# A change to a kernel

A Trainium2 kernel in raw Bass. Each change is traced through the code before it is run; then its result is given, and at the end why.

## The inputs

From the reference program:

~~~python
kernel_name = 'mk_vit_tower_d1_tok_img1024_r4_5c4c7e'
~~~

The reference program's inputs, by name, type and shape:

~~~text
x: float32 [64, 3, 224, 224]
L0_tok_W: float32 [768, 256]
L0_attn_Wq_down: float32 [256, 1024]
L0_attn_Wk_down: float32 [256, 1024]
L0_attn_Wv_down: float32 [256, 1024]
L0_attn_Wq_up_c: float32 [64, 8]
L0_attn_Wq_up_e: float32 [64, 8]
L0_attn_Wk_up_c: float32 [64, 8]
L0_attn_Wk_up_e: float32 [64, 8]
L0_attn_Wv_up: float32 [64, 16]
L0_attn_Wc: float32 [256, 256]
L0_ffn_w1: float32 [1024, 256]
L0_ffn_b1: float32 [1024]
L0_ffn_w2: float32 [256, 1024]
L0_ffn_b2: float32 [256]
~~~

## The kernel

This version passes the check below. Parts that the changes do not touch are left out, as marked.

~~~python
import math
import numpy as np
import concourse.bass as bass
from concourse import mybir
from contextlib import ExitStack
FP32 = mybir.dt.float32
FP32R = mybir.dt.float32r
BF16 = mybir.dt.bfloat16
ALU = mybir.AluOpType
ACT = mybir.ActivationFunctionType
AX = mybir.AxisListType
IMAGES, CHANNELS, SIDE, PATCH = 64, 3, 224, 16
T = (SIDE // PATCH) ** 2
F = CHANNELS * PATCH * PATCH
D = 256
HEADS, LATENT, DH = 16, 64, 16
DR = DH // 2
HID = 1024
THETA, EPS = 10000.0, 1e-5
P = 128
PER = 2
CHUNKS = IMAGES // PER
N = PER * T
Q = T // 2
TILES = N // Q
KF, KD, KH = F // P, D // P, HID // P
KEYS = (P, T - P)
COMBOS = ((0, 0), (1, 0), (2, 0), (0, 1), (1, 1), (0, 2))
ROWS = len(COMBOS) * DH
# ... lines 30 to 35 stand in the diff
        def sb(name, shape, dt=FP32):
            return ctx.enter_context(nc.sbuf_tensor(name, shape, dt))
        tok_hi, tok_lo = sb("tok_hi", [P, KF, D], FP32R), sb("tok_lo", [P, KF, D], FP32R)
        wqk_hi, wqk_lo = sb("wqk_hi", [P, KD, 2 * D], FP32R), sb("wqk_lo", [P, KD, 2 * D], FP32R)
        wv_hi, wv_lo = sb("wv_hi", [P, KD, D], FP32R), sb("wv_lo", [P, KD, D], FP32R)
        wc_hi, wc_lo = sb("wc_hi", [P, KD, D], FP32R), sb("wc_lo", [P, KD, D], FP32R)
        sign1 = sb("sign1", [P, KD, HID], FP32R)
        sign2 = sb("sign2", [P, KH, D], FP32R)
        alpha1, b1 = sb("alpha1", [P, KH]), sb("b1", [P, KH])
# ... lines 45 to 51 left out
def prepare_weights(nc, w):
    with ExitStack() as ctx:
        def sb(name, shape, dt=FP32):
            return ctx.enter_context(nc.sbuf_tensor(name, shape, dt))
        def sem(name):
            return ctx.enter_context(nc.semaphore(name))
        tok = sb("tok_raw", [P, KF, D])
# ... lines 59 to 67 left out
        mean2 = ctx.enter_context(nc.psum_tensor("mean2", [Q, D], FP32))
# ... lines 69 to 140 left out
class Event:
    def __init__(self, ctx, nc, name, per):
        self.sem, self.per = ctx.enter_context(nc.semaphore(name)), per
    def count(self, chunk, k):
        return chunk * self.per + k
    def all(self, chunk):
        return (chunk + 1) * self.per
def there(chunk):
    return not isinstance(chunk, int) or chunk >= 0
def known(eng, value):
    return value if isinstance(value, int) else eng.to_reg(value)
def run_chunks(nc, ctx, sb, w):
    DMA = 16
    def event(name, per):
# ... lines 155 to 161 stand in the diff
    rstd = [sb(f"rstd{i}", [Q, TILES]) for i in range(2)]
    xn = [sb(f"xn{i}", [Q, TILES, D]) for i in range(2)]
    xn_hi = [sb(f"xn_hi{i}", [P, KD, N], FP32R) for i in range(2)]
    xn_lo = [sb(f"xn_lo{i}", [P, KD, N], FP32R) for i in range(2)]
    qk = sb("qk", [P, 4, N])
    turned = sb("turned", [P, 2, N])
    part = [sb(f"part{i}", [P, 4, N], BF16) for i in range(3)]
    q_stack = sb("q_stack", [ROWS + GUARD, HEADS, N], BF16)
    k_stack = sb("k_stack", [ROWS + GUARD, HEADS, N], BF16)
# ... lines 171 to 186 stand in the diff
    score = [bank("score0"), bank("score1")]
    far = [bank("far0"), bank("far1")]
# ... lines 189 to 197 stand in the diff
    rstd_done = [event(f"rstd_done{i}", 1) for i in range(2)]
    xn_done = [event(f"xn_done{i}", 1) for i in range(2)]
    turn_done = [event(f"turn_done{i}", KD) for i in range(2)]
    xn_hi_done = [event(f"xn_hi_done{i}", KD) for i in range(2)]
    xn_lo_done = [event(f"xn_lo_done{i}", KD) for i in range(2)]
    qk_mm_done, qk_ready = event("qk_mm_done", 4), event("qk_ready", 4)
# ... lines 204 to 208 left out
    v_mm_done, v_ready = event("v_mm_done", PER), event("v_ready", PER * 2)
# ... lines 210 to 213 left out
    G = QUADS * PER
    far_done, near_done = event("far_done", 2 * G), event("near_done", G)
    exp_far, exp_near = event("exp_far", 2 * G), event("exp_near", G)
    masked_done, pv_done, o_ready = event("masked_done", 2 * G), event("pv_done", G), event("o_ready", QUADS)
    y_loaded = event("y_loaded", 16 * DMA)
    recip_done, y_done, y_hi_done, y_lo_done = (event("recip_done", 1), event("y_done", 1),
                                                event("y_hi_done", 1), event("y_lo_done", KD))
    proj_done, h1_ready, h1_biased = event("proj_done", 2), event("h1_ready", 2), event("h1_biased", 1)
    up_done, gelu_done, g_hi_done, g_lo_even, g_lo_odd = (event("up_done", KH), event("gelu_done", KH),
                                                          event("g_hi_done", KH), event("g_lo_even", KH // 2),
                                                          event("g_lo_odd", KH // 2))
    down_done, scaled_done, out_ready, out_stored = (event("down_done", 2), event("scaled_done", 2),
                                                     event("out_ready", 2), event("out_stored", DMA))
    const_done = event("const_done", 1)
    CONSTS = 5
    def seen(x):
        return x.bitcast(FP32)
    block = ctx.enter_context(nc.Block())
    @block.sync
    def _(sp):
        def load_x(m, prev):
            src = w["x_in"][m] if isinstance(m, int) else w["x_in"][bass.ds(sp.snap(m), 1)].rearrange("a p k n -> (a p) k n")
            value0 = known(sp, x_hi_done.all(prev)) if there(prev) else 0
            value1 = known(sp, x_lo_done.all(prev)) if there(prev) else 0
            sp.wait_ge(const_done.sem, CONSTS)
            if there(prev):
                sp.wait_ge(x_hi_done.sem, value0)
            if there(prev):
                sp.wait_ge(x_lo_done.sem, value1)
            sp.dma_start(x_raw[:, :, :], src).then_inc(x_loaded.sem, 16)
        def load_guard(c):
            for r in range(GUARD):
                value = known(sp, guard_split.count(c, r + 1))
                sp.wait_ge(const_done.sem, CONSTS)
# ... lines 248 to 262 stand in the diff
                    sp.dma_start(den[rows, :, :], o_sums[32 * j + DH:32 * j + 2 * DH, odd:QUADS:2, :]).then_inc(y_loaded.sem, 16)
                    sp.dma_start(y[rows, :, :], o_sums[32 * j:32 * j + DH, odd:QUADS:2, :]).then_inc(y_loaded.sem, 16)
        def load_stack(n, c):
            value0 = known(sp, far_done.all(c)) if there(c) else 0
            value1 = known(sp, near_done.all(c)) if there(c) else 0
# ... lines 268 to 283 left out
        def store(b):
            dst = (w["y_out"][b] if isinstance(b, int) else w["y_out"][bass.ds(sp.snap(b), 1)].rearrange("a t p d -> (a t) p d"))
# ... lines 286 to 325 stand in the diff
        def turn_ffn(b, front):
# ... lines 327 to 345 stand in the diff
        def project_qk(n, m):
            if m == 0:
                pe.wait_ge(xn_hi_done[0].sem, xn_hi_done[0].all(n))
                pe.wait_ge(xn_lo_done[0].sem, xn_lo_done[0].all(n))
            if m >= 2:
                pe.wait_ge(qk_ready.sem, qk_ready.count(n, m - 1))
            steps = [(k, a, b) for k in range(KD) for a, b in ((w["wqk_hi"], xn_hi[0]), (w["wqk_lo"], xn_hi[0]), (w["wqk_hi"], xn_lo[0]))]
            for i, (k, a, b) in enumerate(steps):
# ... lines 354 to 361 stand in the diff
                for i, (k, a, b) in enumerate(steps):
                    mm = pe.matmul(dense[image][0:keys, kt * D:(kt + 1) * D], a[:, k, at:at + keys], b[:, k, :],
                                   start=(i == 0), stop=(i == len(steps) - 1))
            mm.then_inc(v_mm_done.sem, 1)
        def scores(c, f):
            image, r = divmod(f, 12)
            if f == 0:
# ... lines 369 to 374 stand in the diff
                if there(c - 1):
                    pe.wait_ge(max_done.sem, max_done.all(c - 1))
# ... lines 377 to 400 left out
        def scores_t(c, i):
            quad, image = divmod(i, PER)
            at = image * T
# ... lines 404 to 424 stand in the diff
                               q_stack[:, h, at + P:at + T], start=True, stop=True)
            mm.then_inc(near_done.sem, 1)
        def weigh(c, i):
            quad, image = divmod(i, PER)
            bank = value_banks[quad % 2]
            if i == 0:
                pe.wait_ge(v_ready.sem, v_ready.all(c))
                pe.wait_ge(guard_rest_done.sem, guard_rest_done.all(c))
            if quad >= 2:
                pe.wait_ge(o_ready.sem, o_ready.count(c, quad - 1))
# ... lines 435 to 450 stand in the diff
            for t in (2 * u, 2 * u + 1):
                for i, (k, a, v) in enumerate(steps):
# ... lines 453 to 469 stand in the diff
            pe.wait_ge(gelu_done.sem, gelu_done.count(b, KH - 1 + u))
            for t in (2 * u, 2 * u + 1):
                for m in range(KH):
                    if t == 0:
                        pe.wait_ge(g_hi_done.sem, g_hi_done.count(b, m + 1))
                        lo = g_lo_odd if m % 2 else g_lo_even
                        pe.wait_ge(lo.sem, lo.count(b, m // 2 + 1))
                    for a in (g_hi, g_lo):
# ... lines 478 to 542 stand in the diff
            act.wait_ge(x_loaded.sem, x_loaded.all(m))
            if there(m - 1):
                act.wait_ge(tok_done.sem, tok_done.all(m - 1))
            for half in range(2):
                at = slice(half * KF // 2, (half + 1) * KF // 2)
# ... lines 548 to 557 stand in the diff
                    act.wait_ge(qk_mm_done.sem, qk_mm_done.all(n - 1))
# ... lines 559 to 566 left out
        def keep_qk(n, m):
            act.wait_ge(qk_mm_done.sem, qk_mm_done.count(n, m + 1))
            if m == 0:
                if there(n - 1):
                    act.wait_ge(part2_done.sem, part2_done.all(n - 1))
            act.copy(qk[:, m, :], dense[m % 2][:, 0:N]).then_inc(qk_ready.sem, 1)
        def keep_v(n, image):
            act.wait_ge(v_mm_done.sem, v_mm_done.count(n, image + 1))
            if there(n - 1):
                act.wait_ge(pv_done.sem, pv_done.all(n - 1))
            for kt, keys in enumerate(KEYS):
# ... lines 578 to 659 stand in the diff
        def moments_of(i, n, h):
            for t in range(TILES):
# ... lines 662 to 670 left out
            dve.tensor_scalar(shifted[i][:, :], moments[i][:, :, 1], EPS, None, ALU.add).then_inc(shifted_done[i].sem, 1)
        def normalise(i, n, h):
# ... lines 673 to 678 stand in the diff
            ins.then_inc(xn_done[i].sem, 1)
        def split_turned(i, n):
            for k in range(KD):
# ... lines 682 to 698 stand in the diff
            if f == 0:
# ... lines 700 to 722 left out
        def swap(n, side):
            ready = known(dve, qk_ready.count(n, 2 * side + 2))
            summed = known(dve, rope_done.all(n - 1)) if side == 0 and there(n - 1) else None
            dve.wait_ge(const_done.sem, CONSTS)
            dve.wait_ge(qk_ready.sem, ready)
            if summed is not None:
                dve.wait_ge(rope_done.sem, summed)
            dve.stream_shuffle(turned[:, side, :], qk[:, 2 * side + 1, :], SWAP).then_inc(swapped_done.sem, 1)
# ... lines 731 to 734 left out
        def split_qk(n, side):
# ... lines 736 to 740 left out
            dve.tensor_copy(part[0][:, at, :], qk[:, at, :]).then_inc(part0_done.sem, 1)
            dve.wait_ge(part0_done.sem, part0_done.count(n, side + 1))
            dve.tensor_tensor(qk[:, at, :], qk[:, at, :], part[0][:, at, :], ALU.subtract).then_inc(rest_done.sem, 1)
            dve.wait_ge(rest_done.sem, rest_done.count(n, side + 1))
# ... lines 745 to 756 stand in the diff
            dve.wait_ge(recip_done.sem, recip_done.all(c))
            dve.tensor_tensor(y[:, :, :], y[:, :, :], den[:, :, :], ALU.mult).then_inc(y_done.sem, 1)
        def split_g(b):
            for m in range(KH):
                dve.wait_ge(gelu_done.sem, gelu_done.count(b, m + 1))
# ... lines 762 to 823 stand in the diff
        dve.memset(values[:, :, 1, :, :], 0.0).then_inc(const_done.sem, 1)
        dve.memset(e_near[:, :, :, :], 0.0).then_inc(const_done.sem, 1)
        dve.memset(values[:, :, 0, :, DH:2 * DH], 1.0).then_inc(const_done.sem, 1)
        dve.wait_ge(const_done.sem, const_done.count(0, 2))
        dve.memset(values[0:KEYS[1], :, 1, :, DH:2 * DH], 1.0).then_inc(const_done.sem, 1)
        dve.wait_ge(h_ready.sem, h_ready.all(0))
        moments_of(0, 0, h_new)
        normalise(0, 0, h_new)
        split_turned(0, 0)
        for side in range(2):
# ... lines 834 to 846 stand in the diff
            pool.wait_ge(shifted_done[i].sem, shifted_done[i].all(n))
            if there(n - 1):
                pool.wait_ge(xn_done[i].sem, xn_done[i].all(n - 1))
            pool.tensor_tensor(rstd[i][:, :], shifted[i][:, :], w["minus_half"][:, :], ALU.pow).then_inc(rstd_done[i].sem, 1)
        def bias(b):
            pool.wait_ge(xn_done[1].sem, xn_done[1].all(b))
            pool.tensor_tensor(h1[:, :, :], h1[:, :, :], w["b2"][:, :].unsqueeze(1).to_broadcast([Q, TILES, D]),
                               ALU.add).then_inc(h1_biased.sem, 1)
        def split_x(m, half):
            pool.wait_ge(x_hi_done.sem, x_hi_done.count(m, half + 1))
            if there(m - 1):
                pool.wait_ge(tok_done.sem, tok_done.all(m - 1))
            at = slice(half * KF // 2, (half + 1) * KF // 2)
            pool.tensor_tensor(x_lo[:, at, :], x_raw[:, at, :], seen(x_hi[:, at, :]), ALU.subtract).then_inc(x_lo_done.sem, 1)
        def times_tables(n, side):
            pool.wait_ge(swapped_done.sem, swapped_done.count(n, side + 1))
            pool.tensor_tensor(qk[:, 2 * side + 1, :], qk[:, 2 * side + 1, :], w["cos"][:, :], ALU.mult).then_inc(cos_done.sem, 1)
            pool.tensor_tensor(turned[:, side, :], turned[:, side, :], w["sin"][:, :], ALU.mult).then_inc(sin_done.sem, 1)
        def mask(c, i):
# ... lines 866 to 884 stand in the diff
                pool.tensor_tensor(y_lo[:, k, :], y[:, k, :], seen(y_hi[:, k, :]), ALU.subtract).then_inc(y_lo_done.sem, 1)
        def finish(b):
            pool.wait_ge(h1_biased.sem, h1_biased.all(b))
# ... lines 888 to 916 stand in the diff
        split_x(0, 1)
        power(0, 0)
        split_x(1, 0)
# ... lines 920 to 932 stand in the diff
    a = {k: np.asarray(v) for k, v in inputs.items()}
    side = SIDE // PATCH
    x = a["x"].reshape(IMAGES, CHANNELS, side, PATCH, side, PATCH).transpose(0, 1, 3, 5, 2, 4).reshape(IMAGES, T, F)
# ... lines 936 to 961 left out
~~~

## The check

Each version is built for the chip and then run in the instruction-level simulator with its race detector on. The run must end, and the outputs must be finite and agree with the reference within bounds. A version can fail by a data race, a semaphore race, a deadlock, NaN or inf, wrong values, a read of memory that it has not written, or a refusal by the build. The simulator fills memory that was never written with NaN and refuses most reads of bytes that still belong to an earlier tile.

## Change 1, to the kernel above

~~~diff
--- before.py
+++ after.py
@@ -30,6 +30,8 @@
 GUARD = 3
 QUADS = HEADS // 4
 MASKED = -1e30
+E_SLOTS = 3
+G_SLOTS = 4
 def vit_layer(nc, x_in, tok_in, down_in, up_in, wc_in, w1t_in, w1_in, b1_in, w2t_in, b2_in,
               cos_in, sin_in, mask_in, ident_in, y_out):
     with ExitStack() as ctx:
@@ -155,7 +157,8 @@
         return Event(ctx, nc, name, per)
     x_raw = sb("x_raw", [P, KF, N])
     x_hi, x_lo = sb("x_hi", [P, KF, N], FP32R), sb("x_lo", [P, KF, N], FP32R)
-    h_new, h_old = sb("h_new", [Q, TILES, D]), sb("h_old", [Q, TILES, D])
+    h_new, h_next, h_now, h1 = (sb("h_new", [Q, TILES, D]), sb("h_next", [Q, TILES, D]),
+                                sb("h_now", [Q, TILES, D]), sb("h1", [Q, TILES, D]))
     stats = [sb(f"stats{i}", [Q, TILES, 6]) for i in range(2)]
     moments = [sb(f"moments{i}", [Q, TILES, 2]) for i in range(2)]
     shifted = [sb(f"shifted{i}", [Q, TILES]) for i in range(2)]
@@ -171,16 +174,14 @@
     negmax = sb("negmax", [Q, HEADS, TILES])
     guard = sb("guard", [HEADS * TILES, GUARD, Q], BF16)
     guard_rest = sb("guard_rest", [HEADS * TILES, Q])
-    e_far = sb("e_far", [P, 2, 4, T])
-    e_near = sb("e_near", [P, 2, 4, KEYS[1]])
+    e_far = sb("e_far", [P, E_SLOTS, 4, T])
+    e_near = sb("e_near", [P, E_SLOTS, 4, KEYS[1]])
     values = sb("values", [P, PER, 2, HEADS, 2 * DH])
     o_sums = sb("o_sums", [P, QUADS, N])
-    y, den = sb("y", [P, KD, N]), sb("den", [P, KD, N])
     y_hi, y_lo = sb("y_hi", [P, KD, N], FP32R), sb("y_lo", [P, KD, N], FP32R)
-    h1 = sb("h1", [Q, TILES, D])
-    g = sb("g", [P, 2, N])
+    g = sb("g", [P, G_SLOTS, N])
+    den, y = g[:, 0:KD, :], g[:, KD:2 * KD, :]
     g_hi, g_lo = sb("g_hi", [P, KH, N], FP32R), sb("g_lo", [P, KH, N], FP32R)
-    out = sb("out_sb", [Q, TILES, D])
     def bank(name):
         return ctx.enter_context(nc.psum_tensor(name, [P, 512], FP32))
     dense = [bank("dense0"), bank("dense1")]
@@ -189,9 +190,13 @@
     near = bank("near")
     value_bank = bank("value_bank")
     value_banks = [value_bank, score[0]]
+    far_banks = [far[0], far[1], score[1]]
+    token_banks = [dense[0], near]
+    up_banks = [far[0], far[1], dense[0], dense[1]]
     x_loaded = event("x_loaded", DMA)
     x_hi_done, x_lo_done = event("x_hi_done", 2), event("x_lo_done", 2)
-    tok_done, h_ready, h_moved = event("tok_done", 2), event("h_ready", 2), event("h_moved", 1)
+    tok_done, h_ready = event("tok_done", 2), event("h_ready", 2)
+    in_next, in_now, in_h1 = event("in_next", 1), event("in_now", 1), event("in_h1", 1)
     stats_done = [event(f"stats_done{i}", TILES) for i in range(2)]
     moments_done = [event(f"moments_done{i}", TILES) for i in range(2)]
     shifted_done = [event(f"shifted_done{i}", 1) for i in range(2)]
@@ -248,15 +253,16 @@
                 sp.wait_ge(guard_split.sem, value)
                 sp.dma_start(q_stack[ROWS + r:ROWS + r + 1, :, :], guard[:, r, :]).then_inc(guard_loaded.sem, 16)
         def load_y(c):
-            value0 = known(sp, y_hi_done.all(c - 1)) if there(c - 1) else 0
-            value1 = known(sp, y_lo_done.all(c - 1)) if there(c - 1) else 0
-            value2 = known(sp, o_ready.all(c))
+            hi_split = known(sp, g_hi_done.all(c - 1)) if there(c - 1) else 0
+            even_split = known(sp, g_lo_even.all(c - 1)) if there(c - 1) else 0
+            odd_split = known(sp, g_lo_odd.all(c - 1)) if there(c - 1) else 0
+            summed = known(sp, o_ready.all(c))
             sp.wait_ge(const_done.sem, CONSTS)
             if there(c - 1):
-                sp.wait_ge(y_hi_done.sem, value0)
-            if there(c - 1):
-                sp.wait_ge(y_lo_done.sem, value1)
-            sp.wait_ge(o_ready.sem, value2)
+                sp.wait_ge(g_hi_done.sem, hi_split)
+                sp.wait_ge(g_lo_even.sem, even_split)
+                sp.wait_ge(g_lo_odd.sem, odd_split)
+            sp.wait_ge(o_ready.sem, summed)
             for odd in range(2):
                 for j in range(4):
                     rows = slice(odd * 64 + j * DH, odd * 64 + (j + 1) * DH)
@@ -286,40 +292,47 @@
             value = known(sp, out_ready.all(b))
             sp.wait_ge(const_done.sem, CONSTS)
             sp.wait_ge(out_ready.sem, value)
-            sp.dma_start(dst.rearrange("t p d -> p t d"), out[:, :, :]).then_inc(out_stored.sem, 16)
-        def body(c, attend=True, front=True, ffn=True, prefetch=True):
+            sp.dma_start(dst.rearrange("t p d -> p t d"), h1[:, :, :]).then_inc(out_stored.sem, 16)
+        def body(c, attend=True, front=True, tok=True, prefetch=True, ffn=True):
             if prefetch:
-                load_x(c + 2, c + 1)
+                load_x(c + 3, c + 2)
             if attend:
                 load_guard(c)
-                load_y(c)
             if front:
                 load_stack(c + 1, c)
+            if attend:
+                load_y(c)
             if ffn:
                 store(c - 1)
         load_x(0, -1)
         load_x(1, 0)
+        load_x(2, 1)
         load_stack(0, -1)
         body(0, ffn=False)
         body(1)
-        with sp.Fori(2, CHUNKS - 2) as c:
+        with sp.Fori(2, CHUNKS - 3) as c:
             body(c)
-        body(CHUNKS - 2, prefetch=False)
-        body(CHUNKS - 1, prefetch=False, front=False)
-        body(CHUNKS, prefetch=False, front=False, attend=False)
-        sp.wait_ge(out_stored.sem, out_stored.all(CHUNKS - 1))
+        body(CHUNKS - 3, prefetch=False)
+        body(CHUNKS - 2, prefetch=False, tok=False)
+        body(CHUNKS - 1, prefetch=False, tok=False, front=False)
+        body(CHUNKS, prefetch=False, tok=False, front=False, attend=False)
     @block.tensor
     def _(pe):
         def tokens(n, piece):
             t, half = divmod(piece, 2)
-            u = t // 2
             if piece == 0:
                 pe.wait_ge(x_hi_done.sem, x_hi_done.all(n))
                 pe.wait_ge(x_lo_done.sem, x_lo_done.all(n))
+                if there(n - 1):
+                    pe.wait_ge(qk_ready.sem, qk_ready.count(n - 1, 3))
+            if piece == 4 and there(n - 2):
+                pe.wait_ge(exp_near.sem, exp_near.all(n - 2))
+            if piece == 4 and there(n - 1) and not there(n - 2):
+                pe.wait_ge(h_ready.sem, h_ready.all(n - 1))
             steps = [(k, a, b) for k in range(KF) for a, b in ((x_hi, w["tok_hi"]), (x_lo, w["tok_hi"]), (x_hi, w["tok_lo"]))]
             for i in range(9 * half, 9 * half + 9):
                 k, a, b = steps[i]
-                mm = pe.matmul(dense[u][0:Q, (t % 2) * D:(t % 2 + 1) * D], a[:, k, t * Q:(t + 1) * Q], b[:, k, :],
+                mm = pe.matmul(token_banks[t // 2][0:Q, (t % 2) * D:(t % 2 + 1) * D], a[:, k, t * Q:(t + 1) * Q], b[:, k, :],
                                start=(i == 0), stop=(i == len(steps) - 1))
             if piece % 4 == 3:
                 mm.then_inc(tok_done.sem, 1)
@@ -327,19 +340,21 @@
             pe.wait_ge(xn_done[1].sem, xn_done[1].all(b))
             for k in range(KD):
                 if front:
-                    pe.wait_ge(h_ready.sem, h_ready.count(b + 2, k + 1))
+                    pe.wait_ge(v_ready.sem, v_ready.count(b + 2, 2 * (k + 1)))
                 else:
                     pe.wait_ge(h1_ready.sem, h1_ready.count(b, k + 1))
                 for t in range(TILES):
                     mm = pe.transpose(dense[k][:, t * Q:(t + 1) * Q], xn[1][:, t, k * P:(k + 1) * P], w["ident"][:, :])
                 mm.then_inc(turn_done[1].sem, 1)
-        def turn_front(n, ffn):
+        def turn_front(n):
             pe.wait_ge(xn_done[0].sem, xn_done[0].all(n))
+            if not isinstance(n, int) or n > 2:
+                pe.wait_ge(scaled_done.sem, scaled_done.all(n - 3))
+            elif n > 0:
+                pe.wait_ge(v_ready.sem, v_ready.all(n - 1))
+            else:
+                pe.wait_ge(h_ready.sem, h_ready.all(0))
             for k in range(KD):
-                if ffn:
-                    pe.wait_ge(xn_lo_done[1].sem, xn_lo_done[1].count(n - 2, k + 1))
-                else:
-                    pe.wait_ge(h_ready.sem, h_ready.count(n, k + 1))
                 for t in range(TILES):
                     mm = pe.transpose(dense[k][:, t * Q:(t + 1) * Q], xn[0][:, t, k * P:(k + 1) * P], w["ident"][:, :])
                 mm.then_inc(turn_done[0].sem, 1)
@@ -354,8 +369,13 @@
                 mm = pe.matmul(dense[m % 2][:, 0:N], a[:, k, m * P:(m + 1) * P], b[:, k, :],
                                start=(i == 0), stop=(i == len(steps) - 1))
             mm.then_inc(qk_mm_done.sem, 1)
-        def project_v(n, image):
-            pe.wait_ge(qk_ready.sem, qk_ready.count(n, image + 3))
+        def project_v(n, image, ffn):
+            if ffn:
+                pe.wait_ge(h1_ready.sem, h1_ready.count(n - 2, image + 1))
+            elif image == 0:
+                pe.wait_ge(h_ready.sem, h_ready.count(n + 1, 1))
+            else:
+                pe.wait_ge(qk_ready.sem, qk_ready.count(n, 4))
             steps = [(k, a, b) for k in range(KD) for a, b in ((xn_hi[0], w["wv_hi"]), (xn_lo[0], w["wv_hi"]), (xn_hi[0], w["wv_lo"]))]
             for kt, keys in enumerate(KEYS):
                 at = image * T + kt * P
@@ -369,6 +389,7 @@
                 pe.wait_ge(stack_loaded.sem, stack_loaded.all(c))
                 if there(c - 1):
                     pe.wait_ge(o_ready.sem, o_ready.all(c - 1))
+                    pe.wait_ge(exp_far.sem, exp_far.all(c - 1))
             if f >= 2:
                 pe.wait_ge(max_done.sem, max_done.count(c, f - 1))
             else:
@@ -404,21 +425,18 @@
             if i == 0:
                 pe.wait_ge(guard_loaded.sem, guard_loaded.all(c))
             for pair in range(2):
-                if i > 0:
-                    pe.wait_ge(exp_far.sem, exp_far.count(c, 2 * i + pair - 1))
-                else:
-                    if there(c - 1):
-                        pe.wait_ge(exp_far.sem, exp_far.all(c - 1))
+                unit = 2 * i + pair
+                if unit >= 3:
+                    pe.wait_ge(exp_far.sem, exp_far.count(c, unit - 2))
                 for j in range(2):
                     h = 4 * quad + 2 * pair + j
-                    mm = pe.matmul(far[pair][:, j * T:(j + 1) * T], k_stack[:, h, at:at + P], q_stack[:, h, at:at + T],
+                    mm = pe.matmul(far_banks[unit % 3][:, j * T:(j + 1) * T], k_stack[:, h, at:at + P], q_stack[:, h, at:at + T],
                                    start=True, stop=True)
                 mm.then_inc(far_done.sem, 1)
             if i > 0:
                 pe.wait_ge(exp_near.sem, exp_near.count(c, i))
             else:
-                if there(c - 1):
-                    pe.wait_ge(exp_near.sem, exp_near.all(c - 1))
+                pe.wait_ge(h_ready.sem, h_ready.all(min(c + 1, CHUNKS - 1) if isinstance(c, int) else c + 1))
             for j in range(4):
                 h = 4 * quad + j
                 mm = pe.matmul(near[0:KEYS[1], j * KEYS[1]:(j + 1) * KEYS[1]], k_stack[:, h, at + P:at + T],
@@ -435,16 +453,19 @@
             pe.wait_ge(masked_done.sem, masked_done.count(c, 2 * i + 2))
             for j in range(4):
                 pe.matmul(bank[32 * j:32 * j + 32, image * T:(image + 1) * T], values[:, image, 0, 4 * quad + j, :],
-                          e_far[:, i % 2, j, :], start=True, stop=False, skip_group_check=True)
+                          e_far[:, i % E_SLOTS, j, :], start=True, stop=False, skip_group_check=True)
             for j in range(4):
                 mm = pe.matmul(bank[32 * j:32 * j + 32, image * T + P:(image + 1) * T], values[:, image, 1, 4 * quad + j, :],
-                               e_near[:, i % 2, j, :], start=False, stop=True, skip_group_check=True)
+                               e_near[:, i % E_SLOTS, j, :], start=False, stop=True, skip_group_check=True)
             mm.then_inc(pv_done.sem, 1)
-        def project_out(b, u):
+        def project_out(b, u, front, tok):
+            if tok and u == 0:
+                pe.wait_ge(h_ready.sem, h_ready.count(b + 3, 1))
+            elif front:
+                pe.wait_ge(qk_ready.sem, qk_ready.count(b + 2, 3 + u))
+            elif there(b - 1):
+                pe.wait_ge(scaled_done.sem, scaled_done.count(b - 1, u + 1))
             if u == 0:
-                if there(b - 1):
-                    pe.wait_ge(scaled_done.sem, scaled_done.all(b - 1))
-                pe.wait_ge(v_ready.sem, v_ready.all(min(b + 1, CHUNKS - 1) if isinstance(b, int) else b + 1))
                 pe.wait_ge(y_hi_done.sem, y_hi_done.all(b))
                 pe.wait_ge(y_lo_done.sem, y_lo_done.all(b))
             steps = [(k, a, v) for k in range(KD) for a, v in ((y_hi, w["wc_hi"]), (y_lo, w["wc_hi"]), (y_hi, w["wc_lo"]))]
@@ -453,17 +474,16 @@
                     mm = pe.matmul(dense[u][0:Q, (t % 2) * D:(t % 2 + 1) * D], a[:, k, t * Q:(t + 1) * Q], v[:, k, :],
                                    start=(i == 0), stop=(i == len(steps) - 1))
             mm.then_inc(proj_done.sem, 1)
-        def ffn_up(b, m, front):
-            if m >= 2:
-                pe.wait_ge(gelu_done.sem, gelu_done.count(b, m - 1))
-            elif front:
-                pe.wait_ge(v_ready.sem, v_ready.count(b + 2, 2 * (m + 1)))
+        def ffn_up(b, m):
+            if m >= 4:
+                pe.wait_ge(gelu_done.sem, gelu_done.count(b, m - 3))
             if m == 0:
                 pe.wait_ge(xn_hi_done[1].sem, xn_hi_done[1].all(b))
                 pe.wait_ge(xn_lo_done[1].sem, xn_lo_done[1].all(b))
+                pe.wait_ge(exp_far.sem, exp_far.all(min(b + 1, CHUNKS - 1) if isinstance(b, int) else b + 1))
             steps = [(k, v) for k in range(KD) for v in (xn_hi[1], xn_lo[1])]
             for i, (k, v) in enumerate(steps):
-                mm = pe.matmul(dense[m % 2][:, 0:N], w["sign1"][:, k, m * P:(m + 1) * P], v[:, k, :],
+                mm = pe.matmul(up_banks[m % 4][:, 0:N], w["sign1"][:, k, m * P:(m + 1) * P], v[:, k, :],
                                start=(i == 0), stop=(i == len(steps) - 1))
             mm.then_inc(up_done.sem, 1)
         def ffn_down(b, u):
@@ -478,65 +498,63 @@
                         mm = pe.matmul(dense[u][0:Q, (t % 2) * D:(t % 2 + 1) * D], a[:, m, t * Q:(t + 1) * Q], w["sign2"][:, m, :],
                                        start=(m == 0 and a is g_hi), stop=(m == KH - 1 and a is g_lo))
             mm.then_inc(down_done.sem, 1)
-        def body(c, attend=True, front=True, ffn=True, prefetch=True):
-            n, b = c + 1, c - 1
-            if ffn:
-                project_out(b, 0)
-                project_out(b, 1)
-            piece = 0
+        def body(c, attend=True, front=True, tok=True, prefetch=True, ffn=True):
+            n, m, b = c + 1, c + 2, c - 1
             if attend:
                 for f in range(FILLS):
                     scores(c, f)
-                    if front and f % 2 and piece < 8:
-                        if piece % 4 == 0:
-                            if ffn:
-                                pe.wait_ge(h1_ready.sem, h1_ready.count(b, piece // 4 + 1))
-                            else:
-                                pe.wait_ge(v_ready.sem, v_ready.count(c, 2 * (piece // 4 + 1)))
-                        tokens(n, piece)
-                        piece += 1
+                    if front and f == 3:
+                        turn_front(n)
+                    if front and f in (7, 10, 13, 16):
+                        project_qk(n, (f - 7) // 3)
                 turn_max(c)
-            if ffn:
-                turn_ffn(b, front)
-            if front:
-                turn_front(n, ffn)
-                project_qk(n, 0)
-                project_qk(n, 1)
+            if tok:
+                for piece in range(4):
+                    tokens(m, piece)
             if attend:
                 for i in range(G):
+                    if i >= E_SLOTS:
+                        weigh(c, i - E_SLOTS)
                     scores_t(c, i)
-                    if front and i == 1:
-                        project_qk(n, 2)
-                    if front and i == 3:
-                        project_qk(n, 3)
-                    if front and i == 5:
-                        project_v(n, 0)
-                    if front and i == 7:
-                        project_v(n, 1)
-                    if i >= 2:
-                        weigh(c, i - 2)
-                weigh(c, G - 2)
-                weigh(c, G - 1)
-            if ffn:
-                for m in range(KH):
-                    ffn_up(b, m, front)
+                    if ffn and i == 5:
+                        project_out(b, 0, front, tok)
+                        project_out(b, 1, front, tok)
+                for i in range(G - E_SLOTS, G):
+                    weigh(c, i)
+            elif ffn:
+                project_out(b, 0, front, tok)
+                project_out(b, 1, front, tok)
+            if front:
+                project_v(n, 0, ffn)
+                project_v(n, 1, ffn)
+            if ffn:
+                turn_ffn(b, front)
+            if tok:
+                for piece in range(4, 8):
+                    tokens(m, piece)
+            if ffn:
+                for k in range(KH):
+                    ffn_up(b, k)
                 ffn_down(b, 0)
                 ffn_down(b, 1)
         pe.wait_ge(const_done.sem, const_done.count(0, CONSTS))
         for piece in range(8):
             tokens(0, piece)
-        turn_front(0, False)
-        for m in range(4):
-            project_qk(0, m)
-        for image in range(PER):
-            project_v(0, image)
+        turn_front(0)
+        for k in range(4):
+            project_qk(0, k)
+        for piece in range(8):
+            tokens(1, piece)
+        project_v(0, 0, False)
+        project_v(0, 1, False)
         body(0, ffn=False)
         body(1)
-        with pe.Fori(2, CHUNKS - 2) as c:
+        with pe.Fori(2, CHUNKS - 3) as c:
             body(c)
-        body(CHUNKS - 2, prefetch=False)
-        body(CHUNKS - 1, prefetch=False, front=False)
-        body(CHUNKS, prefetch=False, front=False, attend=False)
+        body(CHUNKS - 3, prefetch=False)
+        body(CHUNKS - 2, prefetch=False, tok=False)
+        body(CHUNKS - 1, prefetch=False, tok=False, front=False)
+        body(CHUNKS, prefetch=False, tok=False, front=False, attend=False)
     @block.scalar
     def _(act):
         def split_x(m):
@@ -548,10 +566,26 @@
                 act.copy(x_hi[:, at, :], x_raw[:, at, :]).then_inc(x_hi_done.sem, 1)
         def keep_h(n, u):
             act.wait_ge(tok_done.sem, tok_done.count(n, u + 1))
-            if u == 0:
-                if there(n - 1):
-                    act.wait_ge(h_moved.sem, h_moved.all(n - 1))
-            act.copy(h_new[:, 2 * u:2 * u + 2, :].rearrange("q t d -> q (t d)"), dense[u][0:Q, 0:2 * D]).then_inc(h_ready.sem, 1)
+            if u == 0 and there(n - 1):
+                act.wait_ge(xn_done[0].sem, xn_done[0].all(n - 1))
+                act.wait_ge(in_next.sem, in_next.all(n - 1))
+            act.copy(h_new[:, 2 * u:2 * u + 2, :].rearrange("q t d -> q (t d)"),
+                     token_banks[u][0:Q, 0:2 * D]).then_inc(h_ready.sem, 1)
+        def move_to_next(n):
+            act.wait_ge(h_ready.sem, h_ready.all(n))
+            if there(n - 1):
+                act.wait_ge(in_now.sem, in_now.all(n - 1))
+            act.copy(h_next[:, :, :], h_new[:, :, :]).then_inc(in_next.sem, 1)
+        def move_to_now(c):
+            act.wait_ge(in_next.sem, in_next.all(c))
+            if there(c - 1):
+                act.wait_ge(in_h1.sem, in_h1.all(c - 1))
+            act.copy(h_now[:, :, :], h_next[:, :, :]).then_inc(in_now.sem, 1)
+        def move_to_h1(b):
+            act.wait_ge(in_now.sem, in_now.all(b))
+            if there(b - 1):
+                act.wait_ge(out_stored.sem, out_stored.all(b - 1))
+            act.copy(h1[:, :, :], h_now[:, :, :]).then_inc(in_h1.sem, 1)
         def split_turned(i, n):
             if i == 0:
                 if there(n - 1):
@@ -578,82 +612,98 @@
                 act.copy(values[0:keys, image, kt, :, 0:DH],
                          dense[image][0:keys, kt * D:(kt + 1) * D].rearrange("k (h d) -> k h d", h=HEADS)).then_inc(v_ready.sem, 1)
         def exps(c, i):
-            if i >= 2:
-                act.wait_ge(pv_done.sem, pv_done.count(c, i - 1))
-            else:
-                if there(c - 1):
-                    act.wait_ge(pv_done.sem, pv_done.all(c - 1))
+            if i >= E_SLOTS:
+                act.wait_ge(pv_done.sem, pv_done.count(c, i - E_SLOTS + 1))
+            elif there(c - 1):
+                act.wait_ge(pv_done.sem, pv_done.all(c - 1))
             for pair in range(2):
                 act.wait_ge(far_done.sem, far_done.count(c, 2 * i + pair + 1))
-                act.activation(e_far[:, i % 2, 2 * pair:2 * pair + 2, :].rearrange("k h q -> k (h q)"), far[pair][:, 0:2 * T],
+                act.activation(e_far[:, i % E_SLOTS, 2 * pair:2 * pair + 2, :].rearrange("k h q -> k (h q)"),
+                               far_banks[(2 * i + pair) % 3][:, 0:2 * T],
                                ACT.Exp).then_inc(exp_far.sem, 1)
             act.wait_ge(near_done.sem, near_done.count(c, i + 1))
-            act.activation(e_near[0:KEYS[1], i % 2, :, :].rearrange("k h q -> k (h q)"), near[0:KEYS[1], 0:4 * KEYS[1]],
+            act.activation(e_near[0:KEYS[1], i % E_SLOTS, :, :].rearrange("k h q -> k (h q)"), near[0:KEYS[1], 0:4 * KEYS[1]],
                            ACT.Exp).then_inc(exp_near.sem, 1)
         def gelus(b):
             for m in range(KH):
                 act.wait_ge(up_done.sem, up_done.count(b, m + 1))
-                if m >= 2:
-                    act.wait_ge(g_hi_done.sem, g_hi_done.count(b, m - 1))
-                    lo = g_lo_odd if m % 2 else g_lo_even
-                    act.wait_ge(lo.sem, lo.count(b, m // 2))
-                else:
-                    if there(b - 1):
-                        act.wait_ge(g_hi_done.sem, g_hi_done.all(b - 1))
-                    lo = g_lo_odd if m % 2 else g_lo_even
-                    if there(b - 1):
-                        act.wait_ge(lo.sem, lo.all(b - 1))
-                act.activation(g[:, m % 2, :], dense[m % 2][:, 0:N], ACT.Gelu, bias=w["b1"][:, m:m + 1],
+                if m == 0:
+                    act.wait_ge(y_lo_done.sem, y_lo_done.all(b))
+                lo = g_lo_odd if m % 2 else g_lo_even
+                if m >= G_SLOTS:
+                    act.wait_ge(g_hi_done.sem, g_hi_done.count(b, m - G_SLOTS + 1))
+                    act.wait_ge(lo.sem, lo.count(b, (m - G_SLOTS) // 2 + 1))
+                elif there(b - 1):
+                    act.wait_ge(g_hi_done.sem, g_hi_done.all(b - 1))
+                    act.wait_ge(lo.sem, lo.all(b - 1))
+                act.activation(g[:, m % G_SLOTS, :], up_banks[m % 4][:, 0:N], ACT.Gelu, bias=w["b1"][:, m:m + 1],
                                scale=w["alpha1"][:, m:m + 1]).then_inc(gelu_done.sem, 1)
         def split_y(c):
             act.wait_ge(y_done.sem, y_done.all(c))
             if there(c - 1):
                 act.wait_ge(proj_done.sem, proj_done.all(c - 1))
             act.copy(y_hi[:, :, :], y[:, :, :]).then_inc(y_hi_done.sem, 1)
-        def body(c, attend=True, front=True, ffn=True, prefetch=True):
-            n, b = c + 1, c - 1
-            if front:
-                keep_h(n, 0)
-                keep_h(n, 1)
-            if ffn:
-                split_turned(1, b)
+        def keep_sums(c, quad):
+            act.wait_ge(pv_done.sem, pv_done.count(c, 2 * quad + 2))
+            if quad == 0 and there(c - 1):
+                act.wait_ge(y_loaded.sem, y_loaded.all(c - 1))
+            act.copy(o_sums[:, quad, :], value_banks[quad % 2][:, 0:N]).then_inc(o_ready.sem, 1)
+        def body(c, attend=True, front=True, tok=True, prefetch=True, ffn=True):
+            n, m, b = c + 1, c + 2, c - 1
+            if tok:
+                split_x(m)
             if front:
                 split_turned(0, n)
-                keep_qk(n, 0)
-                keep_qk(n, 1)
-            if prefetch:
-                split_x(c + 2)
+            if ffn:
+                move_to_h1(b)
+            if attend:
+                move_to_now(c)
+            if front:
+                move_to_next(n)
+                for k in range(4):
+                    keep_qk(n, k)
+            if tok:
+                keep_h(m, 0)
             if attend:
                 for i in range(G):
                     exps(c, i)
-                    if front and i == 1:
-                        keep_qk(n, 2)
-                    if front and i == 3:
-                        keep_qk(n, 3)
+                    if i in (3, 5, 7):
+                        keep_sums(c, (i - 3) // 2)
+                    if ffn and i == 4:
+                        split_y(b)
+                keep_sums(c, QUADS - 1)
+            elif ffn:
+                split_y(b)
             if front:
                 keep_v(n, 0)
                 keep_v(n, 1)
             if ffn:
+                split_turned(1, b)
+            if tok:
+                keep_h(m, 1)
+            if ffn:
                 gelus(b)
-            if attend:
-                split_y(c)
         split_x(0)
         keep_h(0, 0)
         keep_h(0, 1)
         split_x(1)
         split_turned(0, 0)
         act.wait_ge(const_done.sem, const_done.count(0, CONSTS))
-        for m in range(4):
-            keep_qk(0, m)
+        for k in range(4):
+            keep_qk(0, k)
+        move_to_next(0)
+        keep_h(1, 0)
+        keep_h(1, 1)
         keep_v(0, 0)
         keep_v(0, 1)
         body(0, ffn=False)
         body(1)
-        with act.Fori(2, CHUNKS - 2) as c:
+        with act.Fori(2, CHUNKS - 3) as c:
             body(c)
-        body(CHUNKS - 2, prefetch=False)
-        body(CHUNKS - 1, prefetch=False, front=False)
-        body(CHUNKS, prefetch=False, front=False, attend=False)
+        body(CHUNKS - 3, prefetch=False)
+        body(CHUNKS - 2, prefetch=False, tok=False)
+        body(CHUNKS - 1, prefetch=False, tok=False, front=False)
+        body(CHUNKS, prefetch=False, tok=False, front=False, attend=False)
     @block.vector
     def _(dve):
         SWAP = [p ^ 16 for p in range(32)]
@@ -673,6 +723,8 @@
             dve.wait_ge(rstd_done[i].sem, rstd_done[i].all(n))
             if there(n - 1):
                 dve.wait_ge(turn_done[i].sem, turn_done[i].all(n - 1))
+            if i == 1 and there(n - 1):
+                dve.wait_ge(out_ready.sem, out_ready.all(n - 1))
             for t in range(TILES):
                 ins = dve.tensor_scalar(xn[i][:, t, :], h[:, t, :], moments[i][:, t, 0:1], rstd[i][:, t:t + 1],
                                         ALU.subtract, ALU.mult)
@@ -682,17 +734,13 @@
                 dve.wait_ge(xn_hi_done[i].sem, xn_hi_done[i].count(n, k + 1))
                 dve.tensor_tensor(xn_lo[i][:, k, :], dense[k][:, 0:N], seen(xn_hi[i][:, k, :]), ALU.subtract).then_inc(xn_lo_done[i].sem, 1)
         def residual(b):
-            if there(b - 1):
-                dve.wait_ge(out_ready.sem, out_ready.all(b - 1))
+            dve.wait_ge(in_h1.sem, in_h1.all(b))
             for u in range(2):
                 dve.wait_ge(proj_done.sem, proj_done.count(b, u + 1))
                 at = slice(2 * u, 2 * u + 2)
                 dve.tensor_tensor(h1[:, at, :].rearrange("q t d -> q (t d)"), dense[u][0:Q, 0:2 * D],
-                                  h_old[:, at, :].rearrange("q t d -> q (t d)"), ALU.add).then_inc(h1_ready.sem, 1)
+                                  h1[:, at, :].rearrange("q t d -> q (t d)"), ALU.add).then_inc(h1_ready.sem, 1)
             dve.wait_ge(h1_ready.sem, h1_ready.all(b))
-        def move_h(c):
-            dve.wait_ge(h_ready.sem, h_ready.all(c))
-            dve.tensor_copy(h_old[:, :, :], h_new[:, :, :]).then_inc(h_moved.sem, 1)
         def row_max(c, f):
             image, r = divmod(f, 12)
             dve.wait_ge(fill_done.sem, fill_done.count(c, f + 1))
@@ -745,12 +793,6 @@
             dve.tensor_copy(part[1][:, at, :], qk[:, at, :]).then_inc(part1_done.sem, 1)
             dve.wait_ge(part1_done.sem, part1_done.count(n, side + 1))
             dve.tensor_tensor(part[2][:, at, :], qk[:, at, :], part[1][:, at, :], ALU.subtract).then_inc(part2_done.sem, 1)
-        def keep_sums(c, quad):
-            dve.wait_ge(pv_done.sem, pv_done.count(c, 2 * quad + 2))
-            if quad == 0:
-                if there(c - 1):
-                    dve.wait_ge(y_loaded.sem, y_loaded.all(c - 1))
-            dve.tensor_copy(o_sums[:, quad, :], value_banks[quad % 2][:, 0:N]).then_inc(o_ready.sem, 1)
         def divide(c):
             dve.wait_ge(y_loaded.sem, y_loaded.all(c))
             dve.reciprocal(den[:, :, :], den[:, :, :]).then_inc(recip_done.sem, 1)
@@ -762,62 +804,46 @@
                 if m == 0:
                     if there(b - 1):
                         dve.wait_ge(down_done.sem, down_done.all(b - 1))
-                dve.tensor_copy(g_hi[:, m, :], g[:, m % 2, :]).then_inc(g_hi_done.sem, 1)
+                dve.tensor_copy(g_hi[:, m, :], g[:, m % G_SLOTS, :]).then_inc(g_hi_done.sem, 1)
                 if m % 2:
                     dve.wait_ge(g_hi_done.sem, g_hi_done.count(b, m + 1))
-                    dve.tensor_tensor(g_lo[:, m, :], g[:, m % 2, :], seen(g_hi[:, m, :]), ALU.subtract).then_inc(g_lo_odd.sem, 1)
+                    dve.tensor_tensor(g_lo[:, m, :], g[:, m % G_SLOTS, :], seen(g_hi[:, m, :]), ALU.subtract).then_inc(g_lo_odd.sem, 1)
         def scale(b):
-            if there(b - 1):
-                dve.wait_ge(out_stored.sem, out_stored.all(b - 1))
             for u in range(2):
                 dve.wait_ge(down_done.sem, down_done.count(b, u + 1))
-                dve.tensor_tensor(out[:, 2 * u:2 * u + 2, :], dense[u][0:Q, 0:2 * D].rearrange("q (t d) -> q t d", t=2),
+                dve.tensor_tensor(xn[1][:, 2 * u:2 * u + 2, :], dense[u][0:Q, 0:2 * D].rearrange("q (t d) -> q t d", t=2),
                                   w["alpha2"][:, :].unsqueeze(1).to_broadcast([Q, 2, D]), ALU.mult).then_inc(scaled_done.sem, 1)
-        def body(c, attend=True, front=True, ffn=True, prefetch=True):
-            n, b = c + 1, c - 1
-            if ffn:
-                residual(b)
-                moments_of(1, b, h1)
+        def body(c, attend=True, front=True, tok=True, prefetch=True, ffn=True):
+            n, m, b = c + 1, c + 2, c - 1
             if attend:
-                move_h(c)
                 for f in range(FILLS):
                     row_max(c, f)
-                    if f == 3 and ffn:
-                        normalise(1, b, h1)
-                    if f == 19 and front:
-                        dve.wait_ge(h_ready.sem, h_ready.all(n))
-                        moments_of(0, n, h_new)
-            elif ffn:
-                normalise(1, b, h1)
-            if front:
-                normalise(0, n, h_new)
-            if attend:
+                    if front and f == 5:
+                        split_turned(0, n)
+                    if front and f == 13:
+                        swap(n, 0)
+                    if front and f == 20:
+                        swap(n, 1)
                 split_guard(c)
             if ffn:
-                split_turned(1, b)
-            if front:
-                split_turned(0, n)
-                swap(n, 0)
-            if attend:
-                keep_sums(c, 0)
+                divide(b)
             if front:
                 rotate(n, 0)
                 split_qk(n, 0)
-            if attend:
-                keep_sums(c, 1)
-            if front:
-                swap(n, 1)
-            if attend:
-                keep_sums(c, 2)
+            if ffn:
+                residual(b)
+                moments_of(1, b, h1)
             if front:
                 rotate(n, 1)
                 split_qk(n, 1)
-            if attend:
-                keep_sums(c, 3)
-            if ffn:
+            if ffn:
+                normalise(1, b, h1)
+                split_turned(1, b)
                 split_g(b)
-            if attend:
-                divide(c)
+            if tok:
+                dve.wait_ge(h_ready.sem, h_ready.all(m))
+                moments_of(0, m, h_new)
+                normalise(0, m, h_new)
             if ffn:
                 scale(b)
         dve.memset(k_stack[ROWS:ROWS + GUARD, :, :], 1.0).then_inc(const_done.sem, 1)
@@ -834,13 +860,17 @@
             swap(0, side)
             rotate(0, side)
             split_qk(0, side)
+        dve.wait_ge(h_ready.sem, h_ready.all(1))
+        moments_of(0, 1, h_new)
+        normalise(0, 1, h_new)
         body(0, ffn=False)
         body(1)
-        with dve.Fori(2, CHUNKS - 2) as c:
+        with dve.Fori(2, CHUNKS - 3) as c:
             body(c)
-        body(CHUNKS - 2, prefetch=False)
-        body(CHUNKS - 1, prefetch=False, front=False)
-        body(CHUNKS, prefetch=False, front=False, attend=False)
+        body(CHUNKS - 3, prefetch=False)
+        body(CHUNKS - 2, prefetch=False, tok=False)
+        body(CHUNKS - 1, prefetch=False, tok=False, front=False)
+        body(CHUNKS, prefetch=False, tok=False, front=False, attend=False)
     @block.gpsimd
     def _(pool):
         def power(i, n):
@@ -866,19 +896,19 @@
             value = known(pool, exp_far.count(c, 2 * i + 2))
             pool.wait_ge(const_done.sem, CONSTS)
             pool.wait_ge(exp_far.sem, value)
-            tile = e_far[:, i % 2, :, 0:P]
+            tile = e_far[:, i % E_SLOTS, :, 0:P]
             pool.affine_select(out=tile, in_=tile, compare_op=ALU.is_ge, fill=0.0, base=0,
                                pattern=[[0, 4], [1, P]], channel_multiplier=-1).then_inc(masked_done.sem, 1)
             value = known(pool, exp_near.count(c, i + 1))
             pool.wait_ge(const_done.sem, CONSTS)
             pool.wait_ge(exp_near.sem, value)
-            tile = e_near[0:KEYS[1], i % 2, :, :]
+            tile = e_near[0:KEYS[1], i % E_SLOTS, :, :]
             pool.affine_select(out=tile, in_=tile, compare_op=ALU.is_ge, fill=0.0, base=0,
                                pattern=[[0, 4], [1, KEYS[1]]], channel_multiplier=-1).then_inc(masked_done.sem, 1)
         def split_g(b):
             for m in range(0, KH, 2):
                 pool.wait_ge(g_hi_done.sem, g_hi_done.count(b, m + 1))
-                pool.tensor_tensor(g_lo[:, m, :], g[:, 0, :], seen(g_hi[:, m, :]), ALU.subtract).then_inc(g_lo_even.sem, 1)
+                pool.tensor_tensor(g_lo[:, m, :], g[:, m % G_SLOTS, :], seen(g_hi[:, m, :]), ALU.subtract).then_inc(g_lo_even.sem, 1)
         def split_y(c):
             pool.wait_ge(y_hi_done.sem, y_hi_done.all(c))
             for k in range(KD):
@@ -888,29 +918,28 @@
             for u in range(2):
                 pool.wait_ge(scaled_done.sem, scaled_done.count(b, u + 1))
                 at = slice(2 * u, 2 * u + 2)
-                pool.tensor_tensor(out[:, at, :], out[:, at, :], h1[:, at, :], ALU.add).then_inc(out_ready.sem, 1)
-        def body(c, attend=True, front=True, ffn=True, prefetch=True):
-            n, b = c + 1, c - 1
-            if ffn:
-                power(1, b)
-                bias(b)
+                pool.tensor_tensor(h1[:, at, :], xn[1][:, at, :], h1[:, at, :], ALU.add).then_inc(out_ready.sem, 1)
+        def body(c, attend=True, front=True, tok=True, prefetch=True, ffn=True):
+            n, m, b = c + 1, c + 2, c - 1
+            if tok:
+                split_x(m, 0)
+                split_x(m, 1)
             if front:
-                power(0, n)
-            if prefetch:
-                split_x(c + 2, 0)
+                times_tables(n, 0)
+                times_tables(n, 1)
             if attend:
                 for i in range(G):
                     mask(c, i)
-                    if front and i == 0:
-                        times_tables(n, 0)
-                    if front and i == 4:
-                        times_tables(n, 1)
-            if prefetch:
-                split_x(c + 2, 1)
-            if ffn:
+                    if ffn and i == 4:
+                        split_y(b)
+            elif ffn:
+                split_y(b)
+            if ffn:
+                power(1, b)
+                bias(b)
                 split_g(b)
-            if attend:
-                split_y(c)
+            if tok:
+                power(0, m)
             if ffn:
                 finish(b)
         split_x(0, 0)
@@ -920,13 +949,15 @@
         split_x(1, 1)
         times_tables(0, 0)
         times_tables(0, 1)
+        power(0, 1)
         body(0, ffn=False)
         body(1)
-        with pool.Fori(2, CHUNKS - 2) as c:
+        with pool.Fori(2, CHUNKS - 3) as c:
             body(c)
-        body(CHUNKS - 2, prefetch=False)
-        body(CHUNKS - 1, prefetch=False, front=False)
-        body(CHUNKS, prefetch=False, front=False, attend=False)
+        body(CHUNKS - 3, prefetch=False)
+        body(CHUNKS - 2, prefetch=False, tok=False)
+        body(CHUNKS - 1, prefetch=False, tok=False, front=False)
+        body(CHUNKS, prefetch=False, tok=False, front=False, attend=False)
 def kernel(**inputs):
     import concourse.bacc as _bacc
     from concourse.bass_utils import run_bass_kernel_spmd as _run
~~~

### Trace

1. Hunks in order.
 - Constants E_SLOTS=3, G_SLOTS=4.
 - Buffers: h_old and out go; h_next and h_now appear. e_far/e_near get 3 slots, g gets 4. den = g[:, 0:2], y = g[:, 2:4].
 - Banks: far_banks (far0, far1, score1), token_banks (dense0, near), up_banks (far0, far1, dense0, dense1).
 - Events: in_next, in_now, in_h1 replace h_moved.
 - SP: load_y waits on the g splits, store reads h1, load_x runs three ahead, and the last out_stored wait goes.
 - PE: tokens two chunks ahead, turn_front and project_qk among the scores, project_v after attention, project_out at i==5.
 - ACT: moves, keep_sums, three-slot exps, four-slot gelus.
 - DVE: scale writes xn[1], residual is in place, the order is new.
 - Pool: split_x(m), split_y at i==4, finish writes h1.

2. Space per partition. e_far grows by 4·196·4 = 3136 B and e_near by 4·68·4 = 1088 B. g grows by 2·392·4 = 3136 B; y and den free 6272 B. h_next and h_now add 8192 B; h_old and out free 8192 B. Net growth is 1088 B. The full total cannot be formed from the printed lines.

3. Does the x prefetch deadlock? x_raw is single. load_x(2,1) waits x_hi_done.all(1) and x_lo_done.all(1). ACT's split_x(1) waits tok_done.all(0), which PE's tokens(0) gives; Pool's split_x(1, ·) are in its prologue. body(0) then does load_x(3,2), waiting for splits of 2 that ACT and Pool run first in body(0) after tok_done.all(1). SP prefetch in body c is c+3; the last loop c=28 loads 31, and body(29) has none. The counts fit.

4. SP in body(0): load_guard(0), load_stack(1,0), load_y(0). load_stack waits far_done.all(0), near_done.all(0) and the parts of chunk 1. load_y(0) waits o_ready.all(0), given by ACT's keep_sums. Nothing before keep_sums(0,3) needs y(0): split_y(b) at i==4 of body c needs divide(c-1), hence load_y(c-1), which is last but one in SP's body c-1. load_stack(c, c-1) needs split_qk(c), in DVE's body c-1. No cycle there.

5. PE prologue. tokens(0): piece 0 waits the x splits; piece 4 has neither prior chunk and uses near. turn_front(0) waits h_ready.all(0), so dense0 is read. project_qk(0,·): m≥2 waits qk_ready m-1; m=1 uses dense1, whose turned data must have been read, and m=0 waits all xn_lo_done. tokens(1) piece 0 waits qk_ready.count(0,3): dense0's m=2 copy is the third. Piece 4 waits h_ready.all(0) for near. project_v(0,0,False) waits h_ready.count(1,1), so dense0 was evacuated; project_v(0,1) waits qk_ready 4 for dense1. These hold.

6. ACT prologue: split_x(0), keep_h(0), split_x(1), split_turned(0,0), keep_qk, move_to_next(0), keep_h(1,0). keep_h(1,0) waits xn_done[0].all(0) and in_next.all(0). keep_h(1,1) and keep_v follow, in PE's order. DVE's prologue then normalises chunk 1, with turn_done[0].all(0) met and Pool's power(0,1) issued. No blocked wait.

7. body(0): scores(0,f). turn_front(1) at f==3 waits v_ready.all(0): dense0 and dense1 were read by keep_v. DVE's split_turned(0,1) comes after row_max 5; scores f needs max_done of f-1, so f=5 needs row_max 3. project_qk(1,0) at f==7 waits xn_lo_done[0].all(1), given after row_max(5); scores(7) needs row_max 5 only. ACT runs split_x(2), waiting tok_done.all(1), then split_turned(0,1), the moves and keep_qk. project_qk m=2 at f=13 waits qk_ready 2. DVE's swap(1,0) after row_max 13 waits qk_ready.count(1,2): m=1 is issued after f=10. swap(1,1) after row_max 20 waits four, m=3 after f=16. Since FILLS is 24 by divmod(f,12) with two images, all are reached.

8. Swap writes turned while an earlier rotate may read: rope_done.all(n-1) is waited only for side 0, and turned is indexed by side. Before, swap(n,1) followed rotate(n,0) in DVE, and rotate(n-1,1) preceded by a whole body. rope_done.all(n-1) covers both sides and comes earlier in the same queue.

9. keep_qk(n,0) waits part2_done.all(n-1), from body n-2's end part. Pool's times_tables(n,0) then times_tables(n,1) come before mask. swap side 1 is after row_max 20, before any score_t needs masks. No cycle. The stack DMA reads part for n; the rewriting of part in body n-1 is under split_qk's left-out lines.

10. Scores bank use. `score = [score0, score1]`; far_banks adds score1 and value_banks uses score0. scores f=0 waits o_ready.all(c-1) and exp_far.all(c-1). f=1 on score1 comes after the f=0 wait. scores_t units 0, 1, 2 write far0, far1, score1: score1 was last read by row_max for an odd f. turn_max(c), lines left out, comes earlier on PE; guard_loaded.all(c) needs split_guard, queued after every row_max on DVE. turn_max's own target bank is unseen; its result must be read by split_guard before guard_loaded. far0/far1 in body c were last used by ffn_up(c-2), read by gelus(c-2). Does something order PE? PE's ffn_down(b) waits gelu_done count KH-1+u, so u=1 waits all. Closed.

11. Unit u≥3 waits exp_far.count(c, u-2), meaning expo u-3 is done; the bank matches modulo 3. Across bodies G=8 gives 16 units, so unit 0 restarts at far0; all earlier exps were waited. near at i=0 waits h_ready.all(c+1). But tokens(c+2) pieces 0-3 write dense0 only; pieces 4-7 of chunk c+1 wrote near, read by keep_h(c+1,1). At c=31 the min gives 31. Closed.

12. tokens(m) piece 0 in body c waits qk_ready.count(c+1,3), freeing dense0: m=2 is the third. Its dense0 result is read by keep_h(m,0), on ACT after keep_qk 0..3. keep_h(m,0) waits xn_done[0].all(m-1) and in_next.all(m-1); move_to_next(n=m-1) is before. Piece 4 waits exp_near.all(n-2) = exp_near.all(c): near is free. For tokens(2) in body 0 this is exp_near.all(0). Closed.

13. tokens splits each half at piece boundaries: in pieces 0-3, t=0,1 accumulate into columns 0:256 and 256:512 of dense0 one after the other; piece 1 ends t=0 before t=1 starts. First_mm clearing bits after t=0 completes does no harm. No matmul intervenes.

14. project_out(b,0) in body c at i==5 uses dense0: waits h_ready.count(b+3,1) = m's first half. u=1 on dense1 waits qk_ready.count(n,4). In body 29 on (tok=False) u=0 waits qk_ready.count(b+2,3). In body 30 the front is still set; in body 31 scaled_done.count(b-1,u+1), with b=30, from scale(29) in body 30. Body 32: scaled_done(30). Correct. It waits y_hi, y_lo (b): ACT's split_y at i==4 comes after exps(c,4), PE's scores_t(c,4) has been issued; exps(4) needs pv 2, which weigh(c,1) at i=4 gives. ACT's keep_sums(c,0) at i==3 precedes: it waits pv_done 2, that is weigh(c,1), issued by PE at i=4 before scores_t(4). exps(3) waits pv_done 1, from weigh(c,0) at i=3. weigh(c,1) needs masked 4, Pool, no stop. Fine.
 keep_sums(1) is at i=5, pv_done 4, weigh(3) at i=6 of PE, after project_out at i=5, which needs split_y at ACT i==4: earlier. Pool's split_y sits after mask(c,4): masks need exps(4). Good. weigh quad 2 (i=4, at PE i=7) waits o_ready 1; quad 3 (i=6) waits o_ready 2, keep_sums(1) at ACT i=5. Closed.

15. keep_sums(c,0) waits y_loaded.all(c-1). load_y(c-1) waits o_ready.all(c-1) and g splits of c-2. divide(c-1) in DVE body c waits y_loaded. DVE order: split_guard(c) before divide(b); guard is needed by scores_t. Then rotate, residual. No circle.

16. g aliases y and den. load_y(c) overwrites g after split_g(c-1) by g_hi_done, g_lo_even, g_lo_odd all(c-1). split_g(c-1) happens at the end of body c. gelus(b) overwrite g slots after y(b) was read: y_hi copy by ACT itself, y_lo_done.all(b) waited at m==0. den's readers: divide precedes y_done. But gelus(c-1) in body c against load_y(c): load_y(c) waits g splits (c-1), whose data came from those gelus. gelus(c-1) against load_y(c-1): y_lo_done. Does residual's chunk order matter? No. gelu m≥4: waits g_hi m-3 and lo ((m-4)//2+1): m=4 needs g_lo_even 1, m=5 odd 1. g_lo_even is Pool m=0,2,..; right.

17. ffn_up: up_banks m%4; m≥4 waits gelu m-3. m=0 waits exp_far.all(c). far0/far1 free. dense0 (m=2) was last written by turn_ffn k=0, read by split_turned; xn_lo_done[1].all(b) covers both dense banks. ffn_down(b,0) on dense0 waits gelu count KH-1 = 7, so m=6's read is done; u=1 waits 8. In body 32, min gives 31. Good.

18. project_v(n,0,ffn) waits h1_ready.count(n-2, 1): residual(b), b=n-2. Body 0: h_ready.count(2,1), qk_ready 4. turn_ffn k waits v_ready.count(b+2, 2(k+1)): two per image, matching. keep_v waits pv_done.all(n-1) = all(c). Order on ACT: keep_v, split_turned(1,b), keep_h(m,1), gelus. PE: project_v, turn_ffn, tokens 4-7, ffn_up. Matching. xn_done[1](b) needs bias-free normalise, whose power(1,b) is on Pool after masks. DVE: residual(b) waits in_h1.all(b): move_to_h1(b) at the body's start.

19. h1 lifetime. move_to_h1(b) waits in_now.all(b) and out_stored.all(b-1). SP's store(c-1) is last in body c, so out_stored(b-1) comes from SP body c-1, after load_y(c-1), which waits o_ready.all(c-1) and g splits (c-2). store(b-1) waits out_ready, finish(b-1), in Pool body c-1. No cycle. On ACT at body c, this stalls keep_qk but the producers are all in body c-1. bias(b) waits xn_done[1].all(b), then adds to h1; stats and normalise have read. move_to_now(c): waits in_h1.all(c-1), set just above. move_to_next(n): in_now.all(n-1). In body 0, move_to_now(0) has no earlier. Body 32: move_to_h1(31), in_now(31) set in body 31.

20. xn[1] reuse: scale(b) writes xn[1] after down_done(b), later than turn_ffn's reads on PE. finish adds with h1_biased. normalise(1,b) waits out_ready.all(b-1), covering Pool's read. In DVE the two scale writes are to separate halves. scale's write against normalise's write of the same bytes: same engine, with turn_done through down_done. Pool h1 in place: bias waited through h1_biased. Legal operands, one PSUM input in each scale write.

21. dense in turn_front(n), n>2: scaled_done.all(n-3). In body c, n-3 = c-2 is scale in body c-1: both dense banks read. For n=1, 2: v_ready.all(n-1). Body 1, ffn: turn_front(2) after body 1's ffn? No, at f==3 before it; body 0 has no ffn, so v_ready.all(1) is last. In body 2, n=3, scaled_done.all(0). dense in the Fori: n = c+1 non-int, fine. In body 31 the front is off, and PE's project_out waits scaled(29). Closed.

22. xn[0] and h_new: normalise(0,m) waits turn_done[0].all(m-1), set at f==3. keep_h(m,0) waits xn_done[0].all(m-1). xn_hi[0] splitting in body c needs v_mm of the previous chunk, lines left out on ACT; project_v(n-1) is in body c-1. split_turned(0,n) on DVE after row_max 5, xn_lo[0] overwritten after project_v(n-1): xn_hi_done from ACT's waits covers PE.

23. A semaphore question: removing the last out_stored wait in SP. The last store(31) increments out_stored by 16 and nothing waits. Nothing reuses that memory in the kernel; whether the block's end drains DMAs the Trainium skill does not say, and the check's simulator would have to end before queued DMAs for wrong output. A kernel's end draining outstanding queues is unseen.

24. e slots: exps(c,i) i≥3 waits pv i-2; i<3 waits all pv of c-1. i=0 of c uses slot 0, weigh i%3 and mask i%3 agree. The e_near rows 68-127 were zeroed in the memset over all slots. That memset is a constant wait. Does e_near's unwritten tail meet values[.,1]=0? yes.

25. Forecast: no line breaks the traced order. The riskiest new access is g doubling as y/den, closed by `act.wait_ge(y_lo_done.sem, y_lo_done.all(b))` and load_y's three split waits. The residual risk is the dropped final out_stored wait and the unseen left-out waits. A pass is expected.

Verdict before the run: it passes the check (chance of passing: 72 in 100).

### Result

The version failed with a semaphore race.

~~~text
SemaphoreRace: The program ends on core 0 but no engine of the core is ordered after these semaphore increments. Wait for each on core 0 before the program ends (a plain Pool drain also waits for Pool's own DMAs):
  semaphore $176 out_stored: SP (I-702) (incremented it to 512)
~~~

## Trying a fix

Step 23 names the dropped wait. The increment to 512 on `out_stored` is 32 chunks × 16, the last store, `store(31)` on SP; `move_to_h1(31)` waits only for 496. The repair restores the final SP wait; the other printed DMA events keep waiters for their last counts.

~~~diff
--- before.py
+++ after.py
@@ -317,4 +317,5 @@
         body(CHUNKS - 1, prefetch=False, tok=False, front=False)
         body(CHUNKS, prefetch=False, tok=False, front=False, attend=False)
+        sp.wait_ge(out_stored.sem, out_stored.all(CHUNKS - 1))
     @block.tensor
     def _(pe):
~~~

SP issues `store(31)` in its last `body` and then waits for 512, so the final increments are ordered before the program ends. The store needs only `out_ready.all(31)`, which Pool's `finish(31)` gives without waiting for SP, so no cycle arises. Counts and space stay unchanged. The race was reported at the program's end, which makes an earlier hidden fault unlikely; wrong values remain the main risk. Chance of passing: 93 in 100.

The patched version passed the check.

The pass confirms that the missing wait was the fault and that no other failure hid behind it in this check; the patched version was not run on a chip. The patch cures it with one wait at SP's end, and keeps the three-ahead prefetch and every other part of the change. The forecast says the store "needs only `out_ready.all(31)`"; `store` also waits for `const_done`, and `finish(31)` depends, through the residual, on SP's earlier `load_y(31)`.

## Why change 1 failed

The message gives the rule that decides the case: some engine of the core must be ordered after each DMA's increment before the program ends. Before the change SP's own last line kept it. Program order on SP does not, since the DMA finishes after it is issued.

For a chip, the Trainium skill's DMA page says that only the full increment shows that the data has landed; what harm the missing wait would do there is unclear and was not run.

The trace in hindsight. Step 23 saw the very line: "the last store(31) increments out_stored by 16 and nothing waits". It then asked whether memory is reused and called the end of the kernel "unseen", and step 25 kept it as residual risk while forecasting a pass. The open question was not one about the chip: the check lists a semaphore race among its failures, and the removed line was the passing kernel's only wait for the last store. Setting it beside the added wait in `move_to_h1`, which stops one chunk short, leaves one increment of an output DMA without a waiter.

Steps 2 and 3 hold. Step 14 is false where it puts tok=False from body 29 on: `body(CHUNKS - 3, prefetch=False)` is body 29 with tok still true, and tok=False begins with body 30. Step 7 is false where project_qk m=2 "waits qk_ready 2": the code asks `qk_ready.count(n, m - 1)`, which is the first copy of that chunk. Neither slip bears on the failure. Step 7's 24 fills are inferred from `divmod(f, 12)`; FILLS is not printed.

To carry over. When a change removes or moves a final wait on a store's semaphore, compute the last increment's value and the largest value any remaining wait asks for; a DMA's increment above it is left unordered at the program's end unless something else orders it, as the message says a plain Pool drain does for Pool's own DMAs. This check refuses an unordered one.
